# A change to a kernel

A Trainium2 kernel in raw Bass. Each change is traced through the code before it is run; then its result is given, and at the end why.

## The inputs

From the reference program:

~~~python
kernel_name = 'mk_hybrid_d4_jaxref_r8_b51f23'
~~~

The reference program's inputs, by name, type and shape:

~~~text
L0_attn_a_x: float32 [4, 1024, 128]
L0_attn_a_rms_w: float32 [128]
L0_attn_a_in_W: float32 [128, 512]
L0_attn_a_in_b: float32 [512]
L0_attn_a_conv_w: float32 [256, 4]
L0_attn_a_conv_b: float32 [256]
L0_attn_a_A_log: float32 [256, 16]
L0_attn_a_dbc_W: float32 [256, 48]
L0_attn_a_dbc_b: float32 [48]
L0_attn_a_dup_W: float32 [16, 256]
L0_attn_a_dup_b: float32 [256]
L0_attn_a_out_W: float32 [256, 128]
L0_attn_a_out_b: float32 [128]
L0_attn_b_W_attn: float32 [128, 384]
L0_attn_b_W_proj: float32 [128, 128]
L0_ffn_w_up: float32 [512, 128]
L0_ffn_w_down: float32 [128, 512]
L1_attn_a_wq: float32 [128, 128]
L1_attn_a_bq: float32 [128]
L1_attn_a_wk: float32 [128, 128]
L1_attn_a_bk: float32 [128]
L1_attn_a_wv: float32 [128, 128]
L1_attn_a_bv: float32 [128]
L1_attn_a_wo: float32 [128, 128]
L1_attn_a_bo: float32 [128]
L1_attn_b_Wq: float32 [128, 128]
L1_attn_b_bq: float32 [128]
L1_attn_b_Wk: float32 [128, 128]
L1_attn_b_bk: float32 [128]
L1_attn_b_Wv: float32 [128, 128]
L1_attn_b_bv: float32 [128]
L1_attn_b_Wo: float32 [128, 128]
L1_attn_b_bo: float32 [128]
L1_ffn_router_w: float32 [8, 128]
L1_ffn_expert_fc: float32 [8, 128, 512]
L1_ffn_expert_proj: float32 [8, 128, 512]
L2_attn_a_attn_W: float32 [128, 384]
L2_attn_a_attn_b: float32 [384]
L2_attn_a_out_W: float32 [128, 128]
L2_attn_a_out_b: float32 [128]
L2_attn_b_in_proj_w: float32 [800, 128]
L2_attn_b_conv_w: float32 [512, 4]
L2_attn_b_conv_b: float32 [512]
L2_attn_b_dt_bias: float32 [32]
L2_attn_b_A_log: float32 [32]
L2_attn_b_ln_w: float32 [256]
L2_attn_b_out_proj_w: float32 [128, 256]
L2_ffn_W1: float32 [512, 128]
L2_ffn_b1: float32 [512]
L2_ffn_W2: float32 [128, 512]
L2_ffn_b2: float32 [128]
L3_attn_a_Win: float32 [128, 128]
L3_attn_a_b_in: float32 [128]
L3_attn_a_Wg: float32 [128, 128]
L3_attn_a_bg: float32 [128]
L3_attn_a_Wout: float32 [128, 128]
L3_attn_a_bout: float32 [128]
L3_attn_a_convw: float32 [128, 3]
L3_attn_a_convb: float32 [128]
L3_attn_a_A: float32 [128, 16]
L3_attn_a_Wb: float32 [128, 16]
L3_attn_a_bb: float32 [16]
L3_attn_a_Wc: float32 [128, 16]
L3_attn_a_bc: float32 [16]
L3_attn_a_Wdt: float32 [128, 128]
L3_attn_a_bdt: float32 [128]
L3_attn_b_Wq: float32 [128, 64]
L3_attn_b_Wk: float32 [128, 16]
L3_attn_b_Wv: float32 [128, 32]
L3_attn_b_Wp: float32 [128, 128]
L3_attn_b_bp: float32 [128]
L3_ffn_w1_w: float32 [512, 128]
L3_ffn_w1_s: float32 [512]
L3_ffn_w2_w: float32 [512, 128]
L3_ffn_w2_s: float32 [512]
L3_ffn_h1_w: float32 [512, 512]
L3_ffn_h1_s: float32 [512]
L3_ffn_h2_w: float32 [512, 512]
L3_ffn_h2_s: float32 [512]
L3_ffn_w3_w: float32 [128, 512]
L3_ffn_w3_s: float32 [128]
~~~

## The kernel

This version passes the check below. Parts that the changes do not touch are left out, as marked.

~~~python
from contextlib import ExitStack, contextmanager
import numpy as np
import concourse.bass as bass
from concourse import mybir
ALU = mybir.AluOpType
ACT = mybir.ActivationFunctionType
AX = mybir.AxisListType
F32 = mybir.dt.float32
BF16 = mybir.dt.bfloat16
ds = bass.ds
LAYERS = list(range(16))
P = 128
B, S, D = 4, 1024, 128
T = B * S
NT = 512
TILES = T // NT
# ... lines 17 to 28 left out
        def sem(name):
            s = nc.alloc_semaphore(f"{tag}_{name}")
            sems.append(s)
            return s
# ... lines 33 to 35 left out
class Net:
    def __init__(self, nc, ctx, dram):
# ... lines 38 to 44 left out
        self.mean = sb("ones_over_d", [P, P])
# ... lines 46 to 49 left out
        self.one = self.cols[:, 2:3]
        self.zero = self.cols[:, 3:4]
        self.rms_floor = self.cols[:, 4:5]
def load_consts(net):
    nc = net.nc
    with stage(nc, "init") as (sb, ps, sem):
        loaded, made = sem("loaded"), sem("made")
        with nc.Block() as block:
            @block.sync
            def _(sp):
                sp.dma_start(net.x[:, :], net.dram["x"]).then_inc(loaded, 16)
                sp.dma_start(net.ident[:, :], net.dram["ident"]).then_inc(loaded, 16)
                sp.wait_ge(loaded, 32)
            @block.vector
            def _(dve):
                for j, v in enumerate((LN_EPS, RMS_EPS, 1.0, 0.0, RMS_FLOOR)):
                    nc.vector.memset(net.cols[:, j:j + 1], v)
                nc.vector.memset(net.ones[:, :], 1.0)
                nc.vector.memset(net.mean[:, :], 1.0 / D)
                dve.wait_ge(loaded, 32)
                nc.vector.tensor_scalar(net.center[:, :], net.ident[:, :], -1.0 / D, None, ALU.add)
                nc.vector.tensor_copy(net.identb[:, :], net.ident[:, :])
def store_out(net, out):
    nc = net.nc
    with stage(nc, "fin") as (sb, ps, sem):
        stored = sem("stored")
        with nc.Block() as block:
            @block.sync
            def _(sp):
                sp.dma_start(out, net.x[:, :]).then_inc(stored, 16)
                sp.wait_ge(stored, 16)
def layer_norm(net, tag, rms=None):
    nc = net.nc
    x, xn = net.x, net.xn
    R = 4
    with stage(nc, tag) as (sb, ps, sem):
        cen = ps("centered", [P, R, NT])
        var = ps("var", [P, R, NT])
        sq = sb("squares", [P, R, NT])
        lnv = sb("log_var", [P, R, NT])
        rstd = sb("rstd", [P, R, NT])
        ms = sb("mean_square", [P, R, NT]) if rms else None
        root = sb("root", [P, R, NT]) if rms else None
        cen_free = sem("centered_free")
        cen_ready, sq_ready, var_ready = sem("centered"), sem("squares"), sem("var")
        ln_ready, rstd_ready = sem("log_var"), sem("rstd")
        xn_ready, ms_ready, log_ready, root_ready, logr_ready, fac_ready = (sem(n) for n in (
            "xn", "ms", "log_ms", "root", "log_root", "factor"))
# ... lines 98 to 112 stand in the diff
                nc.scalar.preload_act_table_set("natural_log_exp_and_others")
                def square(t):
                    act.wait_ge(cen_ready, t + 1)
                    nc.scalar.activation(sq[:, t % R, :], cen[:, t % R, :], ACT.Square).then_inc(sq_ready, 1)
                def log_var(t):
                    act.wait_ge(var_ready, t + 1)
                    if t >= R:
                        act.wait_ge(rstd_ready, t - R + 1)
                    nc.scalar.activation(lnv[:, t % R, :], var[:, t % R, :], ACT.Ln, bias=net.ln_eps).then_inc(ln_ready, 1)
                def inverse_root(t):
                    act.wait_ge(ln_ready, t + 1)
                    if t >= R:
                        act.wait_ge(ms_ready if rms else xn_ready, t - R + 1)
                    nc.scalar.activation(rstd[:, t % R, :], lnv[:, t % R, :], ACT.Exp, scale=-0.5).then_inc(rstd_ready, 1)
                def log_ms(t):
                    act.wait_ge(ms_ready, t + 1)
                    if t >= R:
                        act.wait_ge(fac_ready, t - R + 1)
                    nc.scalar.activation(root[:, t % R, :], ms[:, t % R, :], ACT.Ln).then_inc(log_ready, 1)
                def root_ms(t):
                    act.wait_ge(log_ready, t + 1)
                    nc.scalar.activation(root[:, t % R, :], root[:, t % R, :], ACT.Exp, scale=0.5).then_inc(root_ready, 1)
                def log_root(t):
                    act.wait_ge(root_ready, t + 1)
                    nc.scalar.activation(root[:, t % R, :], root[:, t % R, :], ACT.Ln,
                                         bias=net.rms_floor).then_inc(logr_ready, 1)
                def factor(t):
# ... lines 140 to 148 stand in the diff
                        if 0 <= t - lag < TILES:
                            step(t - lag)
            @block.vector
            def _(dve):
                for t in range(TILES):
                    dve.wait_ge(rstd_ready, t + 1)
                    a = nc.vector.tensor_tensor(xn[:, t * NT:(t + 1) * NT], cen[:, t % R, :], rstd[:, t % R, :], ALU.mult)
                    if not rms:
                        a.then_inc(xn_ready, 1)
                        dve.wait_ge(xn_ready, t + 1)
                        dve.sem_inc(cen_free, 1)
                        continue
                    if t >= R:
                        dve.wait_ge(log_ready, t - R + 1)
                    nc.vector.tensor_tensor(ms[:, t % R, :], var[:, t % R, :], rstd[:, t % R, :],
                                            ALU.mult).then_inc(cen_free, 1)
                    dve.wait_ge(cen_free, t + 1)
                    nc.vector.tensor_tensor(ms[:, t % R, :], ms[:, t % R, :], rstd[:, t % R, :],
                                            ALU.mult).then_inc(xn_ready, 1)
                    dve.wait_ge(xn_ready, t + 1)
                    nc.vector.tensor_scalar(ms[:, t % R, :], ms[:, t % R, :], 1e-19 if rms[0] == "div" else rms[1], None,
                                            ALU.max if rms[0] == "div" else ALU.add).then_inc(ms_ready, 1)
def ternary_ffn(net, tag, wup, wdn, rms_in, floor, b1=None, b2=None):
# ... lines 172 to 174 left out
    with stage(nc, tag) as (sb, ps, sem):
        if rms_in:
            fac = sb("rms_factor", [P, T])
            layer_norm(net, tag + "_ln", ("div", RMS_FLOOR, fac))
# ... lines 179 to 185 left out
        bias = sb("biases", [P, 8])
# ... lines 187 to 193 left out
        py = ps("down_acc", [P, 2, NT])
# ... lines 195 to 201 left out
        with nc.Block() as block:
            @block.sync
            def _(sp):
                sp.dma_start(w[0][:, :], net.dram[wup]).then_inc(w_in, 16)
                sp.dma_start(w[1][:, :].rearrange("p (k d) -> p k d", k=FC),
                             net.dram[wdn].rearrange("(k p) d -> p k d", p=P)).then_inc(w_in, 16)
                if b1:
                    sp.dma_start(bias[:, 0:4], net.dram[b1]).then_inc(w_in, 16)
                    sp.dma_start(bias[:, 4:5], net.dram[b2]).then_inc(w_in, 16)
# ... lines 211 to 221 left out
            def _(pe):
# ... lines 223 to 225 left out
                with pe.Fori(0, TILES // 2) as i:
# ... lines 227 to 240 left out
            def _(act):
                act.sem_inc(gelu_done, 2)
                with act.Fori(0, TILES // 2) as i:
                    for p in range(2):
                        act.wait_ge(g_free, 2 * i + p + 1)
                        for half in range(2):
                            act.wait_ge(up_ready, 4 * i + 2 * p + half + 1)
                            if b1:
                                for c in range(2):
                                    k = 2 * half + c
                                    a = nc.scalar.activation(g[:, p, k, :], ph[:, half, c, :],
                                                             ACT.Gelu, bias=bias[:, k:k + 1])
# ... lines 253 to 255 left out
                if rms_in:
                    nc.scalar.preload_act_table_set("natural_log_exp_and_others")
                    steps = ((ACT.Ln, {}), (ACT.Exp, dict(scale=0.5)), (ACT.Ln, dict(bias=net.rms_floor)),
                             (ACT.Exp, dict(scale=-1.0)))
                    for k, (func, more) in enumerate(steps):
                        for q in range(4):
                            if k == 0:
                                act.wait_ge(x_ready, TILES + 4 * (q + 1))
# ... lines 264 to 268 left out
            def _(dve):
# ... lines 270 to 282 left out
                for m in range(2):
# ... lines 284 to 286 left out
                    nc.vector.scalar_tensor_tensor(wt[m][:, :], w[m][:, :], thr[:, m:m + 1], neg[:, :],
                                                   ALU.is_gt, ALU.subtract).then_inc(chain, 1)
                    n += 1
                    dve.wait_ge(chain, n)
                    nc.vector.tensor_tensor(wt[m][:, :], wt[m][:, :], w[m][:, :], ALU.subtract).then_inc(chain, 1)
                    n += 1
                    dve.wait_ge(chain, n)
                    nc.vector.tensor_tensor(wt[m][:, :], w[m][:, :], wt[m][:, :], ALU.add).then_inc(chain, 1)
# ... lines 295 to 299 left out
                if rms_in:
                    with dve.Fori(0, TILES) as i:
                        tok = ds(i * NT, NT)
                        nc.vector.tensor_tensor(xn[:, tok], xn[:, tok], fac[:, tok], ALU.mult).then_inc(x_ready, 1)
                with dve.Fori(0, TILES // 2) as i:
                    for p in range(2):
                        tok = ds((2 * i + p) * NT, NT)
                        if rms_in:
# ... lines 308 to 311 left out
                            nc.vector.tensor_tensor(gsq[:, 0:2, :], gsq[:, 0:2, :], gsq[:, 2:4, :], ALU.add).then_inc(chain, 1)
                            dve.wait_ge(chain, c0 + 2)
                            nc.vector.tensor_tensor(ssum[:, :], gsq[:, 0, :], gsq[:, 1, :], ALU.add).then_inc(chain, 1)
# ... lines 315 to 317 left out
                            nc.vector.tensor_copy(y[:, tok], py[:, p, :]).then_inc(x_ready, 1)
                            nc.vector.tensor_scalar(msq[:, tok], pm[:, :], 1.0 / (FC * P), 1e-19,
                                                    ALU.mult, ALU.max).then_inc(x_ready, 1)
                            dve.wait_ge(x_ready, TILES + (2 * i + p) * 2 + 2)
                        else:
                            dve.wait_ge(dn_ready, 2 * i + p + 1)
                            nc.vector.scalar_tensor_tensor(x[:, tok], py[:, p, :], bias[:, 4:5], x[:, tok],
                                                           ALU.add, ALU.add).then_inc(x_ready, 1)
# ... lines 326 to 337 left out
HEADS = 16
# ... lines 339 to 341 left out
AHEAD = 24
TURN_COST = 1200
DECAY_SPAN = 384
def attention(net, tag, w, dq, scale, rope=False, alibi=False, decay=False, bias=False, out_bias=False):
    nc, x, xn, dram = net.nc, net.x, net.xn, net.dram
    R = HEADS * dq
# ... lines 348 to 350 left out
    parts = {n: nc.dram_tensor(f"{tag}_{n}_rows", (B * HEADS * 6 * dq, S), BF16, kind="Internal").ap() for n in "qk"}
# ... lines 352 to 361 left out
def attn_project(net, tag, w, dq, rope, bias, decay, parts, v, qs, ks):
    nc, xn, dram = net.nc, net.xn, net.dram
    R = HEADS * dq
    with stage(nc, tag + "_proj") as (sb, ps, sem):
# ... lines 366 to 371 left out
        part = sb("parts", [P, 2, 3, T], BF16)
# ... lines 373 to 375 left out
        val, hi, rest, mid, low, made, stored, t_free = (sem(n) for n in (
# ... lines 377 to 379 left out
        with nc.Block() as block:
            @block.sync
            def _(sp):
# ... lines 383 to 396 left out
                for b in range(B):
                    sp.wait_ge(hi, 4 * (b + 1))
                    sp.wait_ge(mid, 4 * (b + 1))
                    sp.wait_ge(low, 4 * (b + 1))
                    for j, n in enumerate("qk"):
                        for slot in range(6):
                            sp.dma_start(parts[n].rearrange("(b h s d) t -> b s h d t", b=B, s=6, d=dq)[b, slot],
                                         part[0:R, j, PAIRS[slot][j], b * S:(b + 1) * S]).then_inc(stored, 16)
                sp.wait_ge(stored, 16 * 12 * B)
# ... lines 406 to 423 left out
            def _(dve):
# ... lines 425 to 429 left out
                with dve.Fori(0, B) as b:
                    for h in range(2):
                        for j in range(2):
# ... lines 433 to 435 left out
                            if rope:
# ... lines 437 to 442 left out
                                nc.vector.tensor_tensor(t1[0:R, j, h, :], t1[0:R, j, h, :], t2[0:R, j, h, :],
                                                        ALU.add).then_inc(val, 1)
# ... lines 445 to 482 left out
            def _(pool):
# ... lines 484 to 491 left out
                def third(b, m):
                    h, j = m // 2, m % 2
                    tok = ds(b * S + h * NT, NT)
# ... lines 495 to 507 left out
def attn_core(net, tag, w, dq, r0, scale, alibi, decay, parts, v, qs, ks, heads_out, sums):
# ... lines 509 to 512 left out
    with stage(nc, tag + "_core") as (sb, ps, sem):
# ... lines 514 to 520 left out
        mx = sb("chunk_max", [P, 4, 12])
# ... lines 522 to 529 left out
        a_ready, a_free = sem("scores_a"), sem("scores_a_free")
# ... lines 531 to 533 left out
        o_stored, dec_ready, z_ready = sem("out_stored"), sem("decayed"), sem("acc_zeroed")
# ... lines 535 to 544 left out
        with nc.Block() as block:
# ... lines 546 to 551 left out
            def _(sp):
# ... lines 553 to 575 left out
                def one(n, u, load=True, nxt=True):
# ... lines 577 to 684 left out
            def _(act):
                nc.scalar.preload_act_table_set("natural_log_exp_and_others")
                act.sem_inc(b_free, 2)
                def one(n):
                    for kt in range(KT):
                        for j in range(4):
                            act.wait_ge(b_ready, 32 * n + 4 * kt + j + 1)
                            if j == 0:
                                act.wait_ge(pv_done, KT * n + kt - 1 + PV0)
                            nc.scalar.activation(pt[:, kt % 2, j, kt * P:S], pb[j % 2][:, kt * P:S], ACT.Exp,
                                                 scale=scale).then_inc(b_free, 1)
                with act.Fori(0, GROUPS) as n:
                    one(n)
# ... lines 698 to 768 left out
def attn_output(net, tag, w, out_bias, heads_out, sums, rsums):
    nc, x, dram = net.nc, net.x, net.dram
    with stage(nc, tag + "_out") as (sb, ps, sem):
# ... lines 772 to 775 left out
        py = ps("proj", [P, 2, NT])
# ... lines 777 to 779 left out
        with nc.Block() as block:
# ... lines 781 to 797 left out
            def _(dve):
# ... lines 799 to 802 left out
                def add(t):
                    tok = slice(t * NT, (t + 1) * NT)
# ... lines 805 to 822 left out
            def _(pe):
                pe.wait_ge(w_in, 32 if out_bias else 16)
                for t in range(TILES):
                    b, c = t // 2, t % 2 * NT
                    pe.wait_ge(o_ready, t + 1)
                    pe.wait_ge(y_free, t + 1)
                    nc.tensor.matmul(py[:, t % 2, :], wo[:, :], o[:, b, c:c + NT], start=True,
                                     stop=True).then_inc(y_ready, 1)
EXPERTS = 8
HC = 4
def experts_ffn(net, tag, w):
# ... lines 834 to 836 left out
    with stage(nc, tag) as (sb, ps, sem):
# ... lines 838 to 852 left out
                def _(sp):
                    sp.dma_start(rw[:, :], dram[w["router"]]).then_inc(routed, 16)
                    sp.dma_start(sel[:, :, :], dram["expert_select"]).then_inc(loaded, 16)
                    sp.dma_start(fc[:, :, :], dram[w["fc"]]).then_inc(loaded, 16)
                    sp.dma_start(pj[:, :, :, :], dram[w["proj"]]).then_inc(loaded, 16)
# ... lines 858 to 895 left out
        py = ps("down", [P, NT])
# ... lines 897 to 899 left out
        with nc.Block() as block:
# ... lines 901 to 938 left out
            def _(act):
                act.sem_inc(relu_done, 2)
                with act.Fori(0, TILES) as i:
                    for e in range(E):
                        for half in range(2):
                            n = 2 * (E * i + e) + half
                            act.wait_ge(up_ready, n + 1)
                            act.wait_ge(sq_done, n + 1)
                            nc.scalar.activation(r[:, half, :, :], pu[:, half, :, :], ACT.Relu).then_inc(relu_done, 1)
            @block.vector
            def _(dve):
# ... lines 950 to 958 left out
                with dve.Fori(0, TILES) as i:
# ... lines 960 to 971 left out
                    tok = ds(i * NT, NT)
                    nc.vector.tensor_tensor(x[:, tok], py[:, :], x[:, tok], ALU.add).then_inc(y_free, 1)
def gated_ffn(net, tag):
    nc, x, xn, dram = net.nc, net.x, net.xn, net.dram
    layer_norm(net, tag + "_ln")
    with stage(nc, tag) as (sb, ps, sem):
# ... lines 978 to 983 left out
        with stage(nc, tag + "_gate") as (sb2, ps2, sem2):
# ... lines 985 to 987 left out
            with nc.Block() as block:
                @block.sync
                def _(sp):
                    for t, n in ((w12[0], "w1"), (w12[1], "w2"), (sc, "scales")):
                        sp.dma_start(t[:, :], dram["g3_" + n]).then_inc(loaded, 16)
                    sp.dma_start(wh[0][:, :, :], dram["g3_h1"]).then_inc(loaded, 16)
                    sp.dma_start(wh[1][:, :, :], dram["g3_h2"]).then_inc(loaded, 16)
                    sp.dma_start(w3[:, :, :], dram["g3_w3"]).then_inc(loaded, 16)
                @block.tensor
                def _(pe):
                    pe.wait_ge(loaded, 96)
                    with pe.Fori(0, TILES) as i:
                        for k in range(HC):
                            pe.wait_ge(done, HC * i + k + 1)
                            for m in range(2):
                                mm = nc.tensor.matmul(pg[:, k % 2, m, :], w12[m][:, k * P:(k + 1) * P],
                                                      xn[:, ds(i * NT, NT)], start=True, stop=True)
                            mm.then_inc(ready, 1)
                @block.scalar
                def _(act):
                    act.wait_ge(loaded, 96)
                    nc.scalar.preload_act_table_set("silu_and_others")
                    with act.Fori(0, TILES) as i:
                        for k in range(HC):
                            act.wait_ge(ready, HC * i + k + 1)
                            act.wait_ge(done, HC * i + k + 1)
                            nc.scalar.activation(sg[:, k % 2, :], pg[:, k % 2, 0, :], ACT.Silu,
                                                 scale=sc[:, k:k + 1]).then_inc(silu, 1)
                @block.vector
                def _(dve):
                    dve.sem_inc(done, 2)
                    with dve.Fori(0, TILES) as i:
                        for k in range(HC):
                            dve.wait_ge(silu, HC * i + k + 1)
                            nc.vector.scalar_tensor_tensor(h0[:, k, ds(i * NT, NT)], pg[:, k % 2, 1, :],
                                                           sc[:, 4 + k:5 + k], sg[:, k % 2, :], ALU.mult,
                                                           ALU.mult).then_inc(done, 1)
        g = [sb("gelu1", [P, 2, HC, NT]), sb("gelu2", [P, 2, HC, NT])]
        ph = ps("hidden", [P, 4, NT])
        py = ps("out", [P, 2, NT])
        h_ready, h_done, y_ready, y_free = (sem(n) for n in ("hidden", "gelu", "y", "y_free"))
        with nc.Block() as block:
# ... lines 1030 to 1054 left out
            def _(act):
                act.sem_inc(h_done, 4)
                with act.Fori(0, TILES // 2) as i:
                    for m in range(2):
                        for p in range(2):
                            for k in range(HC):
                                n = 16 * i + 8 * m + 4 * p + k
                                act.wait_ge(h_ready, n + 1)
                                if m and k == 0:
                                    act.wait_ge(y_ready, 2 * i + p + 1)
                                nc.scalar.activation(g[m][:, p, k, :], ph[:, k, :], ACT.Gelu,
                                                     scale=sc[:, 8 + 4 * m + k:9 + 4 * m + k]).then_inc(h_done, 1)
            @block.vector
            def _(dve):
                dve.sem_inc(y_free, 2)
                dve.sem_inc(y_ready, 2)
                with dve.Fori(0, TILES // 2) as i:
                    for p in range(2):
                        tok = ds((2 * i + p) * NT, NT)
                        dve.wait_ge(y_ready, 2 * i + p + 3)
                        nc.vector.scalar_tensor_tensor(x[:, tok], py[:, p, :], sc[:, 16:17], x[:, tok],
                                                       ALU.mult, ALU.add).then_inc(y_free, 1)
NS = 16
def selective_ssm(net, tag, w, H, taps, left, rms, low_rank, a_is_log, residual):
    nc, x, xn, dram = net.nc, net.x, net.xn, net.dram
    PADDED = S + taps - 1
    with stage(nc, tag) as (sb, ps, sem):
        gate = sb("gate", [P, H, T])
        xs = sb("xs", [P, H, T])
# ... lines 1084 to 1086 left out
        acol = sb("a_cols", [P, H, NS])
# ... lines 1088 to 1092 left out
        with ExitStack() as fctx:
            fac = fctx.enter_context(nc.sbuf_tensor(f"{tag}_rms_factor", [P, T], F32)) if rms else None
            layer_norm(net, tag + "_ln", ("rsqrt", RMS_EPS, fac) if rms else None)
            ssm_input(net, tag, w, H, taps, left, rms, fac, gate, xs, cols, bin_, cvb, rmsw, cvw, acol, w_dbc, w_dt,
                      w_out, spread, loaded, PADDED)
        delta = sb("delta", [P, H, T])
        bcp = sb("bc_parts", [P, T], BF16)
        ssm_delta(net, tag, H, low_rank, a_is_log, xs, delta, bcp, dtb, dbb, acol, w_dbc, w_dt)
        ssm_scan(net, tag, H, xs, delta, bcp, acol, spread)
        ssm_output(net, tag, H, xs, gate, w_out, bout, residual)
def ssm_input(net, tag, w, H, taps, left, rms, fac, gate, xs, cols, bin_, cvb, rmsw, cvw, acol, w_dbc, w_dt, w_out,
              spread, loaded, PADDED):
    nc, x, xn, dram = net.nc, net.x, net.xn, net.dram
    with stage(nc, tag + "_in") as (sb, ps, sem):
# ... lines 1107 to 1111 left out
        h_ready, p_ready, p_free, padded, conv, xs_done, chain, pads = (sem(n) for n in (
            "h", "proj", "proj_free", "padded", "conv", "xs", "chain", "pads"))
        M = 2 * H
        with nc.Block() as block:
            @block.sync
            def _(sp):
                for t, n in ((win, "win"), (cols, "cols")):
                    sp.dma_start(t[:, :], dram[w + n]).then_inc(loaded, 16)
                for t, n in ((acol, "a"), (w_dbc, "dbc"), (w_dt, "dt"), (w_out, "out")):
                    sp.dma_start(t[:, :, :], dram[w + n]).then_inc(loaded, 16)
                sp.dma_start(spread[:, :, :], dram["bc_spread"]).then_inc(loaded, 16)
            @block.tensor
            def _(pe):
                pe.wait_ge(loaded, 112)
                with pe.Fori(0, TILES // 2) as i:
                    for p in range(2):
                        tok = ds((2 * i + p) * NT, NT)
                        if rms:
                            pe.wait_ge(h_ready, 2 * i + p + 1)
                        for m in range(M):
                            n = (2 * i + p) * M + m
                            pe.wait_ge(p_free, n + 1)
                            nc.tensor.matmul(pp[:, (p * M + m) % 4, :], win[:, m * P:(m + 1) * P],
                                             hh[:, p, :] if rms else xn[:, tok], start=True, stop=True
                                             ).then_inc(p_ready, 1)
            @block.scalar
            def _(act):
# ... lines 1139 to 1142 left out
                with act.Fori(0, B) as b:
                    for p in range(2):
                        tok = ds((2 * b + p) * NT, NT)
                        for m in range(M):
                            act.wait_ge(p_ready, (2 * b + p) * M + m + 1)
                            src = pp[:, (p * M + m) % 4, :]
                            if m < H:
                                dst = xp[:, m, ds(b, 1), left + p * NT:left + (p + 1) * NT].rearrange("p o t -> p (o t)")
                                nc.scalar.activation(dst, src, ACT.Identity, bias=bin_[:, m:m + 1]).then_inc(p_free, 1)
                            else:
                                nc.scalar.activation(gate[:, m - H, tok], src, ACT.Silu,
                                                     bias=bin_[:, m:m + 1]).then_inc(p_free, 1)
                with act.Fori(0, B) as b:
                    for h in range(H):
                        act.wait_ge(conv, H * b + h + 1)
                        nc.scalar.activation(xs[:, h, ds(b * S, S)], cv[:, 1, h, :], ACT.Silu).then_inc(xs_done, 1)
            @block.vector
            def _(dve):
# ... lines 1161 to 1167 left out
                if rms:
                    with dve.Fori(0, TILES // 2) as i:
                        for p in range(2):
                            tok = ds((2 * i + p) * NT, NT)
                            dve.wait_ge(p_free, (2 * i + p) * M + 1)
                            nc.vector.scalar_tensor_tensor(hh[:, p, :], xn[:, tok], rmsw[:, 0:1], fac[:, tok],
                                                           ALU.mult, ALU.mult).then_inc(h_ready, 1)
                with dve.Fori(0, B) as b:
                    for h in range(H):
                        dve.wait_ge(p_free, 4 + (2 * b + 2) * M)
                        dve.wait_ge(xs_done, H * b + h + 1)
                        for k in range(taps):
                            src = xp[:, h, ds(b, 1), k:k + S].rearrange("p o t -> p (o t)")
                            last = k == taps - 1
                            dst = cv[:, 1 if last else 0, h, :]
                            if k == 0:
                                a = nc.vector.tensor_scalar(dst, src, cvw[:, h, 0:1], cvb[:, h:h + 1], ALU.mult, ALU.add)
                            else:
                                dve.wait_ge(chain, (H * b + h) * (taps - 1) + k + 1)
                                a = nc.vector.scalar_tensor_tensor(dst, src, cvw[:, h, k:k + 1], cv[:, 0, h, :],
                                                                   ALU.mult, ALU.add)
                            a.then_inc(conv if last else chain, 1)
def ssm_delta(net, tag, H, low_rank, a_is_log, xs, delta, bcp, dtb, dbb, acol, w_dbc, w_dt):
    nc = net.nc
    with stage(nc, tag + "_dt") as (sb, ps, sem):
        z = sb("dbc", [P, 2, NT])
        hi = sb("hi", [P, 2, NT], BF16)
        mid = sb("mid", [P, 2, NT], BF16)
        rest = sb("rest", [P, 2, NT])
        ab = sb("softplus", [P, 2, H, 3, NT])
# ... lines 1198 to 1209 stand in the diff
                    for p in range(2):
                        pe.wait_ge(z_done, 2 * i + p + 1)
                        for h in range(H):
                            mm = nc.tensor.matmul(pz[:, p, :], w_dbc[:, h, :], xs[:, h, ds((2 * i + p) * NT, NT)],
                                                  start=(h == 0), stop=(h == H - 1))
                        mm.then_inc(z_ready, 1)
# ... lines 1216 to 1222 stand in the diff
                        mm.then_inc(d_ready, 1)
# ... lines 1224 to 1283 stand in the diff
    NC = 3 - H
    with stage(nc, tag + "_scan") as (sb, ps, sem):
        decay = sb("decay", [P, R, S])
        bs = sb("b_rows", [P, RS, S])
        bx = sb("bx", [P, R, S])
        hs = sb("states", [P, RS, S])
        hc = sb("states_c", [P, R, S])
        pb, pc = ps("b_rows", [P, S]), ps("c_rows", [P, NC, S])
        acc = ps("y", [P, H, S])
        b_ready, bs_done, c_ready, hc_done, y_done, y_out, a_done, bx_done, scanned, paced = (
            sem(n) for n in ("b_rows", "b_copied", "c_rows", "states_c", "summed", "y_out", "decay", "bx", "scanned",
                             "paced"))
        with nc.Block() as block:
            @block.tensor
            def _(pe):
                def b_rows(b, n):
                    s = NS * b + n
                    pe.wait_ge(bs_done, s + 1)
                    for c in range(2):
                        mm = nc.tensor.matmul(pb[:, c * NT:(c + 1) * NT], spread[:, n, :],
                                              bcp[:, ds(b * S + c * NT, NT)], start=True, stop=True)
                    mm.then_inc(b_ready, 1)
                def c_rows(b, n):
                    pe.wait_ge(hc_done, H * (NS * b + n) + H + RS - H * NC)
                    for c in range(2):
                        mm = nc.tensor.matmul(pc[:, n % NC, c * NT:(c + 1) * NT], spread[:, NS + n, :],
                                              bcp[:, ds(b * S + c * NT, NT)], start=True, stop=True)
# ... lines 1311 to 1335 left out
            def _(act):
                nc.scalar.preload_act_table_set("natural_log_exp_and_others")
                act.sem_inc(bs_done, 1)
                def copy_b(b, n):
# ... lines 1340 to 1342 left out
                    nc.scalar.activation(bs[:, n % RS, :], pb[:, :], ACT.Copy).then_inc(bs_done, 1)
                with act.Fori(0, B) as b:
                    copy_b(b, 0)
                    for n in range(NS):
# ... lines 1347 to 1349 left out
                        for h in range(H):
                            q = H * s + h
                            act.wait_ge(scanned, q + 1)
                            act.sem_inc(paced, 1)
                            nc.scalar.activation(decay[:, (n * H + h) % R, :], delta[:, h, ds(b * S, S)], ACT.Exp,
                                                 scale=acol[:, h, n:n + 1]).then_inc(a_done, 1)
            @block.gpsimd
            def _(pool):
                pool.sem_inc(bx_done, RS * H)
                with pool.Fori(0, B) as b:
                    for n in range(NS):
                        s = NS * b + n
                        pool.wait_ge(bs_done, s + 2)
                        for h in range(H):
                            q = H * s + h
                            pool.wait_ge(scanned, q + 1)
                            pool.sem_inc(paced, 1)
                            nc.gpsimd.tensor_tensor(bx[:, (n * H + h) % R, :], xs[:, h, ds(b * S, S)], bs[:, n % RS, :],
                                                    ALU.mult).then_inc(bx_done, 1)
            @block.vector
            def _(dve):
# ... lines 1371 to 1374 left out
                def scan(q, m):
# ... lines 1376 to 1378 left out
                    nc.vector.tensor_tensor_scan(hs[:, m % RS, :], decay[:, m % R, :], bx[:, m % R, :], 0.0, ALU.mult,
                                                 ALU.add).then_inc(scanned, 1)
# ... lines 1381 to 1387 left out
                with dve.Fori(0, B) as b:
# ... lines 1389 to 1394 left out
                    nc.vector.tensor_copy(xs[:, :, ds(b * S, S)], acc[:, :, :]).then_inc(y_out, 1)
def ssm_output(net, tag, H, y, gate, w_out, bout, residual):
    nc, x, xn = net.nc, net.x, net.xn
    with stage(nc, tag + "_out") as (sb, ps, sem):
        py = ps("proj", [P, 2, NT])
        gated, ready, free, added = sem("gated"), sem("ready"), sem("free"), sem("added")
        with nc.Block() as block:
            @block.gpsimd
            def _(pool):
                with pool.Fori(0, TILES) as i:
                    tok = ds(i * NT, NT)
                    nc.gpsimd.tensor_tensor(y[:, :, tok], y[:, :, tok], gate[:, :, tok], ALU.mult).then_inc(gated, 1)
            @block.tensor
            def _(pe):
                with pe.Fori(0, TILES // 2) as i:
                    for p in range(2):
                        pe.wait_ge(gated, 2 * i + p + 1)
                        pe.wait_ge(free, 2 * i + p + 1)
                        for h in range(H):
                            mm = nc.tensor.matmul(py[:, p, :], w_out[:, h, :], y[:, h, ds((2 * i + p) * NT, NT)],
                                                  start=(h == 0), stop=(h == H - 1))
                        mm.then_inc(ready, 1)
            @block.vector
            def _(dve):
                if residual:
                    nc.vector.tensor_tensor(x[:, :], x[:, :], xn[:, :], ALU.add).then_inc(added, 1)
                    dve.wait_ge(added, 1)
                dve.sem_inc(free, 2)
                with dve.Fori(0, TILES // 2) as i:
                    for p in range(2):
                        tok = ds((2 * i + p) * NT, NT)
                        dve.wait_ge(ready, 2 * i + p + 1)
                        nc.vector.scalar_tensor_tensor(x[:, tok], py[:, p, :], bout[:, 0:1], x[:, tok],
                                                       ALU.add, ALU.add).then_inc(free, 1)
SSD_HEADS, SSD_P = 32, 8
UNITS = T // P
CPS = S // P
# ... lines 1432 to 1449 left out
def ssd_input(net, tag, xbc, zs, dt, w_out, PADDED, taps, DI):
    nc, xn, dram = net.nc, net.xn, net.dram
    with stage(nc, tag + "_in") as (sb, ps, sem):
# ... lines 1453 to 1460 left out
        loaded, p_ready, p_free, z_ready, z_silu, z_free, conv, xs_done, chain, pads = (sem(n) for n in (
            "loaded", "proj", "proj_free", "z", "z_silu", "z_free", "conv", "xs", "chain", "pads"))
        with nc.Block() as block:
            @block.sync
            def _(sp):
                for t, n in ((w, "w"), (wz, "wz")):
                    sp.dma_start(t[:, :], dram["d2_" + n]).then_inc(loaded, 16)
                sp.dma_start(cvw[:, :, :], dram["d2_conv"]).then_inc(loaded, 16)
                sp.dma_start(w_out[:, :, :], dram["d2_out"]).then_inc(loaded, 16)
                sp.dma_start(dtb[:, :], dram["d2_dtb"].to_broadcast((P, SSD_HEADS))).then_inc(loaded, 16)
                sp.dma_start(lnw[:, :], dram["d2_lnw"].to_broadcast((P, DI))).then_inc(loaded, 16)
            @block.tensor
            def _(pe):
                pe.wait_ge(loaded, 96)
                with pe.Fori(0, TILES) as i:
                    for m in range(4):
                        pe.wait_ge(p_free, 4 * i + m + 1)
                        nc.tensor.matmul(pp[:, m, :], w[:, m * P:(m + 1) * P], xn[:, ds(i * NT, NT)],
                                         start=True, stop=True).then_inc(p_ready, 1)
                for u in range(UNITS):
                    if u >= 2:
                        pe.wait_ge(z_free, u - 1)
                    nc.tensor.matmul(pz[:, u % 2, 0:DI + SSD_HEADS], xn[:, u * P:(u + 1) * P], wz[:, :],
                                     start=True, stop=True).then_inc(z_ready, 1)
            @block.scalar
            def _(act):
                nc.scalar.preload_act_table_set("silu_and_others")
                act.sem_inc(p_free, 4)
                with act.Fori(0, B) as b:
                    for p in range(2):
                        for m in range(4):
                            act.wait_ge(p_ready, 8 * b + 4 * p + m + 1)
                            dst = xbc[:, m, ds(b, 1), 3 + p * NT:3 + (p + 1) * NT].rearrange("p o t -> p (o t)")
                            nc.scalar.activation(dst, pp[:, m, :], ACT.Copy).then_inc(p_free, 1)
                for u in range(UNITS):
                    act.wait_ge(z_ready, u + 1)
# ... lines 1497 to 1503 left out
            def _(dve):
# ... lines 1505 to 1508 left out
                for u in range(UNITS):
                    dve.wait_ge(z_silu, u + 1)
                    nc.vector.tensor_tensor(dt[:, u, :], pz[:, u % 2, DI:DI + SSD_HEADS], dtb[:, :],
                                            ALU.add).then_inc(z_free, 1)
# ... lines 1513 to 1529 left out
            def _(pool):
                pool.wait_ge(loaded, 96)
                for u in range(UNITS):
                    pool.wait_ge(z_silu, u + 1)
                    nc.gpsimd.tensor_tensor(zs[:, u, :], zs[:, u, :], lnw[:, :], ALU.mult)
def ssd_steps(net, tag, dt, e_cs, e_out, e_all, csp):
# ... lines 1536 to 1538 left out
    with stage(nc, tag + "_dt") as (sb, ps, sem):
# ... lines 1540 to 1544 left out
        rest = sb("rest", [SSD_HEADS, 2, NT])
# ... lines 1546 to 1549 left out
        part = sem("parts")
        with nc.Block() as block:
            @block.sync
            def _(sp):
                sp.dma_start(tri[:, :], dram["triangle"]).then_inc(loaded, 16)
                sp.dma_start(last[:, :], dram["last_row"]).then_inc(loaded, 16)
                sp.dma_start(arow[:, 0, :], dram["d2_alog"].to_broadcast((P, SSD_HEADS))).then_inc(loaded, 16)
            @block.scalar
            def _(act):
                nc.scalar.preload_act_table_set("natural_log_exp_and_others")
                act.wait_ge(loaded, 48)
                nc.scalar.activation(t1[:, :], flat(dt), ACT.Abs).then_inc(c, 1)
                act.wait_ge(c, 1)
                nc.scalar.activation(t2[:, :], t1[:, :], ACT.Exp, scale=-1.0).then_inc(c, 1)
                act.wait_ge(c, 2)
                nc.scalar.activation(t3[:, :], t2[:, :], ACT.Ln, bias=net.one).then_inc(c, 1)
                nc.scalar.activation(arow[:, :, :], arow[:, :, :], ACT.Exp).then_inc(c, 1)
                act.wait_ge(c, 8)
                nc.scalar.activation(flat(e_cs), flat(cs), ACT.Exp).then_inc(c, 1)
                nc.scalar.activation(flat(e_all), t2[:, :], ACT.Exp).then_inc(c, 1)
                nc.scalar.activation(flat(e_out), t3[:, :], ACT.Exp).then_inc(c, 1)
            @block.vector
            def _(dve):
                nc.vector.memset(csp[96:P, :], 0.0)
                dve.wait_ge(c, 4)
                nc.vector.scalar_tensor_tensor(flat(dt), flat(dt), 0.0, t3[:, :], ALU.max, ALU.add).then_inc(c, 1)
# ... lines 1576 to 1586 left out
                for m in range(TILES):
                    tok = slice(m * NT, (m + 1) * NT)
# ... lines 1589 to 1623 left out
def ssd_chunks(net, tag, xbc, dt, e_cs, e_out, e_all, csp, DI):
# ... lines 1625 to 1628 left out
    with stage(nc, tag + "_chunks") as (sb, ps, sem):
# ... lines 1630 to 1643 left out
        py, po, pst = ps("y_diag", [P, NT]), ps("y_off", [P, NT]), ps("state", [P, NT])
        loaded, staged, g_ready, g_taken, l_ready, l_done, m_done = (sem(n) for n in (
# ... lines 1646 to 1648 left out
        with nc.Block() as block:
            @block.sync
            def _(sp):
                sp.dma_start(pick[:, :, :], dram["bc_spread"]).then_inc(loaded, 16)
                sp.dma_start(npick[:, :, :], dram["neg_pick"]).then_inc(loaded, 16)
                for j in range(4):
                    sp.dma_start(mask[:, j, :], dram["mask_k"]).then_inc(loaded, 16)
# ... lines 1656 to 1665 left out
            def _(pool):
                def one(u, b, c, p, more):
                    pool.wait_ge(y_done, u + 1)
                    src = xbc[:, :, ds(b, 1), ds(c * P, P)].rearrange("p m o t -> p m (o t)")
                    nc.gpsimd.tensor_copy(st[:, p, :, :], src).then_inc(staged, 1)
                units(pool, one)
            @block.tensor
            def _(pe):
# ... lines 1674 to 1696 left out
                def one(u, b, c, p, more):
# ... lines 1698 to 1726 left out
            def _(act):
                nc.scalar.preload_act_table_set("natural_log_exp_and_others")
                act.sem_inc(l_done, 2)
                def one(u, b, c, p, more):
                    for g in range(NG):
                        act.wait_ge(l_ready, NG * u + g + 1)
                        act.wait_ge(m_done, NG * u + g + 1)
                        nc.scalar.activation(dec[:, g % 2, :, :], pl[g % 2][:, :, :], ACT.Exp).then_inc(l_done, 1)
                units(act, one)
            @block.vector
            def _(dve):
# ... lines 1738 to 1744 left out
                def take(u, p):
                    tok = pg[:, P:P + DI].rearrange("p (h e) -> p h e", e=SSD_P)
# ... lines 1747 to 1784 left out
        sq = sb("squares", [P, CPS, DI])
# ... lines 1786 to 1788 left out
        py = ps("turned", [P, 2, 2, NT])
# ... lines 1790 to 1868 left out
        net = Net(nc, ctx, dram)
# ... lines 1870 to 1901 left out
    hi = a.astype(bf)
    mid = (a - hi.astype(np.float32)).astype(bf)
# ... lines 1904 to 1923 left out
    hi, lo = np.floor(pos / 8) * 8, pos % 8
# ... lines 1925 to 1939 left out
    row, one = (lambda v: v.reshape(1, -1)), (lambda v: v.reshape(-1, 1))
# ... lines 1941 to 1976 left out
        for at, n in ((0, "bin"), (4, "cvb"), (6, "dtb"), (8, "dbb"), (9, "rms"), (10, "bout")):
# ... lines 1978 to 2042 left out
~~~

## The check

Each version is built for the chip and then run in the instruction-level simulator with its race detector on. The run must end, and the outputs must be finite and agree with the reference within bounds. A version can fail by a data race, a semaphore race, a deadlock, NaN or inf, wrong values, a read of memory that it has not written, or a refusal by the build. The simulator fills memory that was never written with NaN and refuses most reads of bytes that still belong to an earlier tile.

## Change 1, to the kernel above

~~~diff
--- before.py
+++ after.py
@@ -98,15 +98,15 @@
         with nc.Block() as block:
             @block.tensor
             def _(pe):
-                for t in range(TILES + 2):
+                for t in range(TILES + 1):
                     if t < TILES:
                         if t >= R:
                             pe.wait_ge(cen_free, t - R + 1)
                         nc.tensor.matmul(cen[:, t % R, :], net.center[:, :], x[:, t * NT:(t + 1) * NT],
                                          start=True, stop=True).then_inc(cen_ready, 1)
-                    if t >= 2:
-                        pe.wait_ge(sq_ready, t - 1)
-                        nc.tensor.matmul(var[:, (t - 2) % R, :], net.mean[:, :], sq[:, (t - 2) % R, :],
+                    if t >= 1:
+                        pe.wait_ge(sq_ready, t)
+                        nc.tensor.matmul(var[:, (t - 1) % R, :], net.mean[:, :], sq[:, (t - 1) % R, :],
                                          start=True, stop=True).then_inc(var_ready, 1)
             @block.scalar
             def _(act):
@@ -140,9 +140,9 @@
                     act.wait_ge(logr_ready if rms[0] == "div" else log_ready, t + 1)
                     nc.scalar.activation(rms[2][:, t * NT:(t + 1) * NT], root[:, t % R, :], ACT.Exp,
                                          scale=-1.0 if rms[0] == "div" else -0.5).then_inc(fac_ready, 1)
-                steps = [(0, square), (2, log_var), (3, inverse_root)]
+                steps = [(0, square), (1, log_var), (1, inverse_root)]
                 if rms:
-                    steps += [(5, log_ms), (6, root_ms), (7, log_root), (8, factor)] if rms[0] == "div" else [
+                    steps += [(4, log_ms), (5, root_ms), (6, log_root), (7, factor)] if rms[0] == "div" else [
                         (5, log_ms), (6, factor)]
                 for t in range(TILES + steps[-1][0]):
                     for lag, step in steps:
@@ -1198,12 +1198,12 @@
         mx = sb("before_softplus", [P, 2, H, NT])
         pz = ps("dbc", [P, 2, NT])
         pd = ps("delta", [P, 2, H, NT])
-        z_ready, z_done, d_ready, l_done, u_done, parts, a_chain, d_chain = (sem(n) for n in (
-            "dbc", "dbc_done", "delta", "log_done", "u_done", "parts", "act_chain", "dve_chain"))
+        z_ready, z_done, hi_done, rest_done, mid_done, low_done = (sem(n) for n in (
+            "dbc", "dbc_biased", "hi", "rest", "mid", "low_stored"))
+        stored, paced = sem("parts_stored"), sem("paced")
+        d_ready, mx_done, abs_done, exp_done, log_done, delta_done, a_ready = (sem(n) for n in (
+            "delta_product", "delta_biased", "abs", "exp", "log", "delta", "a_exp"))
         with nc.Block() as block:
-            @block.gpsimd
-            def _(pool):
-                nc.gpsimd.memset(bcp[96:P, :], 0.0)
             @block.tensor
             def _(pe):
                 with pe.Fori(0, TILES // 2) as i:
@@ -1216,7 +1216,7 @@
                     for p in range(2):
                         if low_rank:
                             pe.wait_ge(z_done, 2 * i + p + 3)
-                        pe.wait_ge(u_done, 2 * i + p + 1)
+                        pe.wait_ge(mx_done, 2 * i + p + 1)
                         for h in range(H):
                             src = z[:, p, :] if low_rank else xs[:, h, ds((2 * i + p) * NT, NT)]
                             mm = nc.tensor.matmul(pd[:, p, h, :], w_dt[:, h, :], src, start=True, stop=True)
@@ -1224,60 +1224,79 @@
             @block.scalar
             def _(act):
                 nc.scalar.preload_act_table_set("natural_log_exp_and_others")
-                C = [0]
+                act.sem_inc(low_done, 2)
+                act.sem_inc(stored, 2)
+                act.sem_inc(delta_done, 2)
                 if a_is_log:
-                    nc.scalar.activation(acol[:, :, :], acol[:, :, :], ACT.Exp).then_inc(a_chain, 1)
-                    C[0] = 1
+                    nc.scalar.activation(acol[:, :, :], acol[:, :, :], ACT.Exp).then_inc(a_ready, 1)
                 with act.Fori(0, TILES // 2) as i:
                     for p in range(2):
-                        act.wait_ge(d_chain, 2 * (2 * i + p) + 1)
-                        for h in range(H):
-                            q = (2 * i + p) * H + h
-                            nc.scalar.activation(ab[:, p, h, 0, :], mx[:, p, h, :], ACT.Abs).then_inc(a_chain, 1)
-                            act.wait_ge(a_chain, 2 * q + C[0] + 1)
-                            nc.scalar.activation(ab[:, p, h, 1, :], ab[:, p, h, 0, :], ACT.Exp,
-                                                 scale=-1.0).then_inc(a_chain, 1)
-                            act.wait_ge(a_chain, 2 * q + C[0] + 2)
-                            a = nc.scalar.activation(ab[:, p, h, 2, :], ab[:, p, h, 1, :], ACT.Ln, bias=net.one)
-                        a.then_inc(l_done, 1)
+                        t = 2 * i + p
+                        act.wait_ge(z_done, t + 3)
+                        act.wait_ge(low_done, t + 1)
+                        act.wait_ge(stored, t + 1)
+                        nc.scalar.activation(hi[0:96, p, :], z[0:96, p, :], ACT.Copy).then_inc(hi_done, 1)
+                    for p in range(2):
+                        t = 2 * i + p
+                        act.wait_ge(rest_done, t + 1)
+                        nc.scalar.activation(mid[0:96, p, :], rest[0:96, p, :], ACT.Copy).then_inc(mid_done, 1)
+                        act.wait_ge(hi_done, t + 1)
+                        nc.scalar.activation(bcp[0:32, ds(t * NT, NT)], hi[0:32, p, :], ACT.Copy)
+                        act.wait_ge(mid_done, t + 1)
+                        act.sem_inc(paced, 1)
+                        nc.scalar.activation(bcp[32:64, ds(t * NT, NT)], mid[32:64, p, :], ACT.Copy).then_inc(stored, 1)
+                    for p in range(2):
+                        t = 2 * i + p
+                        act.wait_ge(mx_done, t + 3)
+                        act.wait_ge(delta_done, t + 1)
+                        nc.scalar.activation(ab[:, p, :, 0, :], mx[:, p, :, :], ACT.Abs).then_inc(abs_done, 1)
+                        act.wait_ge(abs_done, t + 1)
+                        nc.scalar.activation(ab[:, p, :, 1, :], ab[:, p, :, 0, :], ACT.Exp, scale=-1.0).then_inc(exp_done, 1)
+                        act.wait_ge(exp_done, t + 1)
+                        nc.scalar.activation(ab[:, p, :, 2, :], ab[:, p, :, 1, :], ACT.Ln, bias=net.one).then_inc(log_done, 1)
             @block.vector
             def _(dve):
+                nc.vector.memset(bcp[96:P, :], 0.0)
                 dve.sem_inc(z_done, 2)
-                dve.sem_inc(u_done, 2)
+                dve.sem_inc(mx_done, 2)
                 if a_is_log:
-                    dve.wait_ge(a_chain, 1)
+                    dve.wait_ge(a_ready, 1)
                     nc.vector.tensor_scalar(acol[:, :, :], acol[:, :, :], -1.0, None, ALU.mult)
                 with dve.Fori(0, TILES // 2) as i:
                     for p in range(2):
                         t = 2 * i + p
-                        tok = ds(t * NT, NT)
                         dve.wait_ge(z_ready, t + 1)
                         nc.vector.tensor_scalar(z[:, p, :], pz[:, p, :], dbb[:, 0:1], None, ALU.add).then_inc(z_done, 1)
-                        dve.wait_ge(z_done, t + 3)
-                        nc.vector.tensor_copy(hi[0:96, p, :], z[0:96, p, :]).then_inc(parts, 1)
-                        dve.wait_ge(parts, 3 * t + 1)
+                    for p in range(2):
+                        t = 2 * i + p
+                        dve.wait_ge(hi_done, t + 1)
                         nc.vector.tensor_tensor(rest[0:96, p, :], z[0:96, p, :], hi[0:96, p, :], ALU.subtract
-                                                ).then_inc(parts, 1)
-                        nc.vector.tensor_copy(bcp[0:32, tok], hi[0:32, p, :])
-                        dve.wait_ge(parts, 3 * t + 2)
-                        nc.vector.tensor_copy(mid[0:96, p, :], rest[0:96, p, :]).then_inc(parts, 1)
-                        dve.wait_ge(parts, 3 * t + 3)
-                        nc.vector.tensor_copy(bcp[32:64, tok], mid[32:64, p, :])
-                        nc.vector.tensor_tensor(bcp[64:96, tok], rest[64:96, p, :], mid[64:96, p, :], ALU.subtract)
+                                                ).then_inc(rest_done, 1)
                     for p in range(2):
                         t = 2 * i + p
-                        tok = ds(t * NT, NT)
                         dve.wait_ge(d_ready, t + 1)
                         for h in range(H):
                             a = nc.vector.tensor_scalar(mx[:, p, h, :], pd[:, p, h, :], dtb[:, h:h + 1], None,
                                                         ALU.add)
-                        a.then_inc(d_chain, 1)
-                        dve.wait_ge(l_done, t + 1)
-                        nc.vector.scalar_tensor_tensor(delta[:, :, tok], mx[:, p, :, :], 0.0, ab[:, p, :, 2, :],
-                                                       ALU.max, ALU.add).then_inc(d_chain, 1)
-                        dve.wait_ge(d_chain, 2 * t + 2)
-                        nc.vector.tensor_tensor(xs[:, :, tok], xs[:, :, tok], delta[:, :, tok],
-                                                ALU.mult).then_inc(u_done, 1)
+                        a.then_inc(mx_done, 1)
+                    for p in range(2):
+                        t = 2 * i + p
+                        dve.wait_ge(mid_done, t + 1)
+                        nc.vector.tensor_tensor(bcp[64:96, ds(t * NT, NT)], rest[64:96, p, :], mid[64:96, p, :],
+                                                ALU.subtract).then_inc(low_done, 1)
+                    for p in range(2):
+                        t = 2 * i + p
+                        dve.wait_ge(log_done, t + 1)
+                        nc.vector.scalar_tensor_tensor(delta[:, :, ds(t * NT, NT)], mx[:, p, :, :], 0.0, ab[:, p, :, 2, :],
+                                                       ALU.max, ALU.add).then_inc(delta_done, 1)
+            @block.gpsimd
+            def _(pool):
+                with pool.Fori(0, TILES // 2) as i:
+                    for p in range(2):
+                        t = 2 * i + p
+                        tok = ds(t * NT, NT)
+                        pool.wait_ge(delta_done, t + 3)
+                        nc.gpsimd.tensor_tensor(xs[:, :, tok], xs[:, :, tok], delta[:, :, tok], ALU.mult)
 def ssm_scan(net, tag, H, xs, delta, bcp, acol, spread):
     nc = net.nc
     R, RS = 2, 4
~~~

### Trace

1. Hunks in order.
- Hunk 1, `layer_norm` PE: the var product trails the cen product by one tile instead of two. Touches PSUM `cen`, `var`, buffer `sq`, semaphores `cen_free`, `sq_ready`, `var_ready`.
- Hunk 2, `layer_norm` ACT lags: log_var 2→1, inverse_root 3→1; in the "div" form 5,6,7,8→4,5,6,7. Touches `lnv`, `rstd`, `ms`, `root`.
- Hunk 3, `ssm_delta`: new semaphores; the pool memset of `bcp` goes.
- Hunk 4, PE: the `pd` product waits on `mx_done` in place of `u_done`.
- Hunk 5: ACT takes the `hi`, `mid` and `bcp[0:64]` copies and merges the heads; DVE is split into phases and takes the memset; the pool multiplies `xs` by `delta`.

2. PE loop of `layer_norm`, TILES = 8, R = 4. t=0: cen(0). t=1: cen(1), then `sq_ready`≥1, var(0). t=4: `cen_free`≥1, cen(4), `sq_ready`≥4, var(3). t=8: no cen, `sq_ready`≥8, var(7). Eight var products, as before. Does var(t-1) overwrite a slot still being read? var(4) at t=5 follows `cen_free`≥2, so tiles 0 and 1 are finished on DVE. var(7) at t=8 overwrites var(3). The last wait was `cen_free`≥4 at t=7, which means tile 3 is finished: in the rms form its `cen_free` increment sits on the instruction that reads `var[:, t % R, :]`. log_var(3) precedes rstd(3), which DVE awaited. The margin is exact and enough.

3. `sq`: square(4) overwrites slot 0, read by var(0). At ACT trip 4, log_var(0) has already awaited `var_ready`≥1 (trip 1). Covered. `cen`: cen(4) needs `cen_free`≥1, and DVE reached that through rstd(0), itself after square(0).

4. Can the shorter lags lock up? ACT trip 1: square(1), log_var(0) needing `var_ready`≥1 (PE t=1 after cen(1) and `sq_ready`≥1, which square(0) of trip 0 raises), inverse_root(0) needing `ln_ready`≥1, incremented by the instruction just ahead. Trip 4: square(4) needs cen(4), hence `cen_free`≥1, hence DVE tile 0, hence rstd(0) from trip 1. Trip 5: inverse_root(4) waits `ms_ready`≥1 or `xn_ready`≥1, DVE tile 0, which has no `log_ready` wait. Trip 7: square(7) needs `cen_free`≥4, tile 3, rstd(3) from trip 4. None of these needs a later ACT trip.

5. rms form. DVE tile 4 waits `log_ready`≥1 before rewriting `ms` slot 0. In "div", log_ms(0) is at trip 4; in "rsqrt" it stays at trip 5. Neither depends on DVE tile 4. Trip 8 in "div": log_ms(4) waits `fac_ready`≥1; factor(0) is at trip 7, earlier on the queue. "rsqrt": log_ms(4) at trip 9, factor(0) at trip 6. Trips end at 8+7=15, so factor(7) runs at trip 14. `rstd` slot reuse is guarded by `ms_ready`, the last of the tile's DVE instructions. The layer norm closes.

6. PE in `ssm_delta`. pz(t) waits `z_done`≥t+1, with 2 from DVE at the start; t=2 needs 3, which is z(0) taken. pd(t) waits `mx_done`≥t+1, again with 2 preset; t=2 needs mx(0), which read `pd[:, 0]`. Is the bank really free then? The increment is on the last head, and the Trainium skill's PSUM page states ScalarE and VectorE queues are strict FIFO, so the earlier head is finished too. Low rank also needs z(t): `z_done`≥t+3.

7. ACT and DVE, trip i=0. DVE A: z(0), z(1), `z_done` 3, 4. ACT A: `z_done`≥3, `low_done`≥1 and `stored`≥1 (both preset 2), hi(0); then hi(1). DVE B: `hi_done`≥1, rest(0). Its read of `z`, from its own queue, is covered because hi(0) awaited `z_done`≥3. ACT B: `rest_done`≥1, mid(0), `hi_done`≥1, bcp[0:32], `mid_done`≥1, bcp[32:64], `stored` 3. DVE C: `d_ready`≥1, mx(0), `mx_done` 3. DVE D: `mid_done`≥1, bcp[64:96], `low_done` 3. ACT C: `mx_done`≥3, `delta_done`≥1 (preset), abs, exp, ln, with waits on `abs_done` and `exp_done` between. DVE E: `log_done`≥1, delta(0), `delta_done` 3. Each wait is fed by an earlier phase, so no cycle on this trip.

8. Trip i=1, t=2, and likewise the last, t=6 and 7. z(2) overwrites z(0): readers were ACT hi(0) (DVE awaited `hi_done`≥1), DVE's own rest(0) (known complete from `mid_done`≥1), and PE pd(0) (DVE awaited `d_ready`≥1). hi(2) overwrites hi(0): rest(0) was awaited by `rest_done`≥1, and the bcp copy precedes the `stored` increment awaited as `stored`≥3. mid(2) overwrites mid(0): `low_done`≥3 and `stored`≥3 stand ahead of hi(2). rest(2): the read by mid(0) was awaited, and low(0) is covered by hi(2) having awaited `low_done`≥3. ab(2): `delta_done`≥3. Feeding: low(0) and delta(0) come from the previous trip, so no deadlock. At t=7 the thresholds are `low_done`≥8, `stored`≥8, `delta_done`≥8; tile 5 brings each to 2+6=8.

9. `mx` has no explicit guard: mx(2) overwrites mx(0), read by ACT abs(0) and DVE delta(0). abs(0) precedes `log_done`≥1, awaited. delta(0) is on the same FIFO queue with z(2), z(3) and rest(2) between; rest(2) awaits `hi_done`≥3, which follows z(2)'s completion increment, which follows delta(0). Ordered.

10. Semaphores with two incrementers: `low_done` and `delta_done` get 2 from ACT and the rest from DVE. Could the pool's `delta_done`≥t+3 be met by the wrong mix? DVE's first increment follows `log_done`≥1, which ACT raises after its `sem_inc(delta_done, 2)`. So 3 means the preset and delta(0). `low_done` is ordered the same way through `mid_done`. `stored`, `z_done` and `mx_done` each have a single incrementing engine.

11. Pool multiply: `xs[:, :, tok]` in place after `delta_done`≥t+3. Readers of that token range: pz(t), and pd(t) when not low rank. delta(t) follows mx(t), which follows `d_ready`≥t+1, so both are finished. PE's later products use other token ranges. `delta` is read after its full write. Each Q7 core stays on its own partitions, and SBUF operands are legal for GpSimd. Nothing later in this block reads `xs` scaled.

12. Legality and values. The `bcp` starts 0, 32, 64 match their inputs' start quadrants. The memset of `bcp[96:P]` moves to DVE and keeps covering those partitions. ACT Copy, Abs, Exp, Ln use the loaded set that the passing scan and softplus use. The hi/mid/low split is the same arithmetic; a merged-head activation `ab[:, p, :, k, :]` matches `mx[:, p, :, :]` in shape. `acol` keeps exp, then `a_ready`, then negation. Removed names `u_done`, `l_done`, `parts`, `a_chain`, `d_chain` have no remaining use in the printed function. Fifteen semaphores replace eight for this stage.

13. Weighing. No fault was found. The riskiest new access is var(7) over var(3) at PE t=8 together with the pool's in-place `xs` write; the first is closed by `pe.wait_ge(cen_free, t - R + 1)` at t=7, the second by `pool.wait_ge(delta_done, t + 3)`. The forecast is a pass; the remaining risk is how the race detector credits same-queue order for `mx`.

Verdict before the run: it passes the check (chance of passing: 88 in 100).

### Result

The version passed the check.

## Why change 1 passed

A near version failed with a data race:

~~~text
RaceCondition: Serialization hazard (Pool instruction with Q7 core 0 writing SBUF partitions 96-111 then Pool instruction with Q7 core 6 writing SBUF partitions 96-111): the earlier instruction is Pool instruction #5 and engine Pool is only synchronized with Pool instructions through #4 when the current instruction issues; two Q7 cores both reading, or both writing, the same 16 SBUF partitions at the same time can corrupt data and hang the Pool engine (seen on trn2 hardware). Make the Pool engine wait for the earlier instruction's completion before it issues the current one.
Earlier instruction:
[cut]
~~~

From that version to this one:

~~~diff
--- before.py
+++ after.py
@@ -1257,4 +1257,5 @@
             @block.vector
             def _(dve):
+                nc.vector.memset(bcp[96:P, :], 0.0)
                 dve.sem_inc(z_done, 2)
                 dve.sem_inc(mx_done, 2)
@@ -1291,5 +1292,4 @@
             @block.gpsimd
             def _(pool):
-                nc.gpsimd.memset(bcp[96:P, :], 0.0)
                 with pool.Fori(0, TILES // 2) as i:
                     for p in range(2):
~~~

The place that could most easily have broken is the start of the Pool block. Its new multiply, `nc.gpsimd.tensor_tensor(xs[:, :, tok], ...)`, starts at partition 0, so core 6 writes partitions 96-111. The near version kept `nc.gpsimd.memset(bcp[96:P, :], 0.0)` just ahead on the same queue. Cores count from the operand's start, so there core 0 wrote 96-111. The message reports exactly that, core 0 then core 6, with Pool synchronized only through #4. Its pair is likely this memset (#5) and the first multiply, since the listing is cut.

`pool.wait_ge(delta_done, t + 3)` orders DVE's delta, not the memset. The rule is the message's: two Q7 cores must not both write the same 16 partitions unless Pool waits for the earlier instruction's completion. The Trainium skill's GPSIMD page adds that consecutive Pool instructions are no barrier between cores.

The passing version puts `nc.vector.memset(bcp[96:P, :], 0.0)` on DVE. Every Pool instruction left in the block then starts at partition 0, so each 16 partitions keep one core. The kernel before the change had the Pool memset as that block's only Pool instruction. What separates it from `ssm_scan`'s Pool multiplies is left out.

The trace in hindsight. The forecast was right. Steps 2 to 10 decided it by following the slot reuses, waits and presets of both functions. Step 11 closed the Pool with "Each Q7 core stays on its own partitions", true here because the multiplies all start at partition 0. Step 12 noted that the memset "moves to DVE" but only asked whether it still covers `bcp[96:P]`. Neither step joined the two, so the hazard that the near version met was never posed. The result settles step 13's doubt about `mx` for the simulator's race detector only; the chip was not run. No decisive step rested on left-out lines.

To carry over. When a change adds a Pool compute instruction to a block, compare the start partition of its operands with that of its Pool neighbours. If they differ and the ranges overlap, look for a wait on the earlier instruction's own completion.
